# Rotary embedding of the later self-attention groups by swapping partition pairs with DMA instead of a second projection

A Trainium2 kernel in raw Bass, reviewed for correctness before it was run.

## The reference

~~~python
import numpy as np
import jax
import jax.numpy as jnp
def _softmax(x, axis=-1):
    return jax.nn.softmax(x, axis=axis)
def _gelu(x):
    return jax.nn.gelu(x, approximate=True)
def _silu(x):
    return jax.nn.silu(x)
def _sigmoid(x):
    return jax.nn.sigmoid(x)
def _layernorm(x, axis=-1, eps=1e-05):
    m = jnp.mean(x, axis=axis, keepdims=True)
    v = jnp.var(x, axis=axis, keepdims=True)
    return (x - m) / jnp.sqrt(v + eps)
def _scatter_add(tgt, idx, src, axis=0):
    return tgt.at[idx].add(src)
def _segment_sum(src, seg, n):
    return jax.ops.segment_sum(src, seg, n)
kernel_name = 'mk_decoder_preln_d1_seqx_r8_5b6403'
def setup_inputs(seed: int=0):
    np.random.seed(seed)
    _w = jnp.asarray
    def _rec_inputs():
        import jax
        import jax.numpy as jnp
        _rk = jax.random.key(seed)
        x = -0.0002928 + 1 * jax.random.normal(jax.random.fold_in(_rk, 1), (32, 128, 128), jnp.float32)
        _lenS = 128 - jax.random.randint(jax.random.fold_in(_rk, 7), (32,), 0, max(1, 128 // 4) + 1, jnp.int32)
        _lenS2 = 77 - jax.random.randint(jax.random.fold_in(_rk, 8), (32,), 0, max(1, 77 // 4) + 1, jnp.int32)
        _ctx_1024P = jax.random.normal(jax.random.fold_in(_rk, 11), (32, 16, 128), jnp.float32)
        _ctx_1024c = jax.random.dirichlet(jax.random.fold_in(_rk, 511), 0.3 * jnp.ones((16,), jnp.float32), (32, 77))
        _ctx_1024t = jnp.einsum('bsk,bkd->bsd', _ctx_1024c, _ctx_1024P)
        _ctx_1024t = _ctx_1024t * jax.lax.rsqrt(jnp.mean(jnp.square(_ctx_1024t)) + 1e-12) * 0.953939
        ctx_1024 = -1.39393e-06 + 0.999914 * (_ctx_1024t + 0.3 * jax.random.normal(jax.random.fold_in(_rk, 611), (32, 77, 128), jnp.float32))
        return (x, ctx_1024)
    x, ctx_1024 = _rec_inputs()
    def _L0_attn_setup():
        import jax, jax.numpy as jnp
        import numpy as np
        B, L, D, H = (2, 256, 128, 16)
        HD = D // H
        ROPE_BASE = 10000.0
        def _rope(x):
            seq, hd = (x.shape[2], x.shape[3])
            inv_freq = 1.0 / ROPE_BASE ** (jnp.arange(0, hd, 2, dtype=jnp.float32) / hd)
            freqs = jnp.arange(seq, dtype=jnp.float32)[:, None] * inv_freq
            cos = jnp.repeat(jnp.cos(freqs), 2, axis=-1)
            sin = jnp.repeat(jnp.sin(freqs), 2, axis=-1)
            xp = x.reshape(*x.shape[:-1], hd // 2, 2)
            x_rot = jnp.stack([-xp[..., 1], xp[..., 0]], axis=-1).reshape(x.shape)
            return x * cos + x_rot * sin
        key = jax.random.key(seed)
        ks = jax.random.split(key, 9)
        s = 1.0 / np.sqrt(D)
        mk = lambda k: jax.random.normal(k, (D, D), dtype=jnp.float32) * s
        return {'x': jax.random.normal(ks[0], (B, L, D), dtype=jnp.float32), 'Wq': mk(ks[1]), 'bq': jnp.zeros((D,), jnp.float32), 'Wk': mk(ks[2]), 'bk': jnp.zeros((D,), jnp.float32), 'Wv': mk(ks[3]), 'bv': jnp.zeros((D,), jnp.float32), 'Wp': mk(ks[4]), 'bp': jnp.zeros((D,), jnp.float32)}
    _L0_attn_all = _L0_attn_setup()
    _L0_attn_in = {k: v for k, v in _L0_attn_all.items() if k in ('Wq', 'bq', 'Wk', 'bk', 'Wv', 'bv', 'Wp', 'bp')}
    del _L0_attn_all
    def _L0_xattn_setup():
        import jax, jax.numpy as jnp
        import numpy as np
        D_MODEL = 128
        N_HEAD = 16
        D_K = D_MODEL // N_HEAD
        def _split_heads(x):
            B, S, _ = x.shape
            return x.reshape(B, S, N_HEAD, D_K).transpose(0, 2, 1, 3)
        key = jax.random.key(seed)
        ks = jax.random.split(key, 11)
        B, S = (2, 256)
        scale = 1.0 / np.sqrt(D_MODEL)
        inp = {'q': jax.random.normal(ks[0], (B, S, D_MODEL), jnp.float32), 'k': jax.random.normal(ks[1], (B, S, D_MODEL), jnp.float32), 'v': jax.random.normal(ks[2], (B, S, D_MODEL), jnp.float32), 'Wq': jax.random.normal(ks[3], (D_MODEL, D_MODEL), jnp.float32) * scale, 'bq': jnp.zeros((D_MODEL,), jnp.float32), 'Wk': jax.random.normal(ks[4], (D_MODEL, D_MODEL), jnp.float32) * scale, 'bk': jnp.zeros((D_MODEL,), jnp.float32), 'Wv': jax.random.normal(ks[5], (D_MODEL, D_MODEL), jnp.float32) * scale, 'bv': jnp.zeros((D_MODEL,), jnp.float32), 'Wo': jax.random.normal(ks[6], (D_MODEL, D_MODEL), jnp.float32) * scale, 'bo': jnp.zeros((D_MODEL,), jnp.float32)}
        return inp
    _L0_xattn_all = _L0_xattn_setup()
    _L0_xattn_in = {k: v for k, v in _L0_xattn_all.items() if k in ('Wq', 'bq', 'Wk', 'bk', 'Wv', 'bv', 'Wo', 'bo')}
    del _L0_xattn_all
    def _L0_ffn_setup():
        import jax, jax.numpy as jnp
        import numpy as np
        D = 128
        H = 512
        E = 8
        B = 2
        T = 256
        LN_EPS = 1e-05
        def _layer_norm(r, gamma, beta):
            mu = jnp.mean(r, axis=-1, keepdims=True)
            var = jnp.mean(jnp.square(r - mu), axis=-1, keepdims=True)
            return (r - mu) * jax.lax.rsqrt(var + LN_EPS) * gamma + beta
        key = jax.random.key(seed)
        ks = jax.random.split(key, 9)
        s_in = 1.0 / np.sqrt(D)
        s_hid = 1.0 / np.sqrt(H)
        x = jax.random.normal(ks[0], (B, T, D), dtype=jnp.float32)
        Wg = jax.random.uniform(ks[1], (D, E), jnp.float32, -s_in, s_in)
        bg = jax.random.uniform(ks[2], (E,), jnp.float32, -s_in, s_in)
        W1 = jax.random.uniform(ks[3], (E, D, H), jnp.float32, -s_in, s_in)
        b1 = jax.random.uniform(ks[4], (E, H), jnp.float32, -s_in, s_in)
        W2 = jax.random.uniform(ks[5], (E, H, D), jnp.float32, -s_hid, s_hid)
        b2 = jax.random.uniform(ks[6], (E, D), jnp.float32, -s_hid, s_hid)
        gamma = jnp.ones((D,), jnp.float32)
        beta = jnp.zeros((D,), jnp.float32)
        return {'x': x, 'Wg': Wg, 'bg': bg, 'W1': W1, 'b1': b1, 'W2': W2, 'b2': b2, 'gamma': gamma, 'beta': beta}
    _L0_ffn_all = _L0_ffn_setup()
    _L0_ffn_in = {k: v for k, v in _L0_ffn_all.items() if k in ('Wg', 'bg', 'W1', 'b1', 'W2', 'b2', 'gamma', 'beta')}
    del _L0_ffn_all
    return {'x': x, 'ctx_1024': ctx_1024, 'L0_attn_Wq': _L0_attn_in['Wq'], 'L0_attn_bq': _L0_attn_in['bq'], 'L0_attn_Wk': _L0_attn_in['Wk'], 'L0_attn_bk': _L0_attn_in['bk'], 'L0_attn_Wv': _L0_attn_in['Wv'], 'L0_attn_bv': _L0_attn_in['bv'], 'L0_attn_Wp': _L0_attn_in['Wp'], 'L0_attn_bp': _L0_attn_in['bp'], 'L0_xattn_Wq': _L0_xattn_in['Wq'], 'L0_xattn_bq': _L0_xattn_in['bq'], 'L0_xattn_Wk': _L0_xattn_in['Wk'], 'L0_xattn_bk': _L0_xattn_in['bk'], 'L0_xattn_Wv': _L0_xattn_in['Wv'], 'L0_xattn_bv': _L0_xattn_in['bv'], 'L0_xattn_Wo': _L0_xattn_in['Wo'], 'L0_xattn_bo': _L0_xattn_in['bo'], 'L0_ffn_Wg': _L0_ffn_in['Wg'], 'L0_ffn_bg': _L0_ffn_in['bg'], 'L0_ffn_W1': _L0_ffn_in['W1'], 'L0_ffn_b1': _L0_ffn_in['b1'], 'L0_ffn_W2': _L0_ffn_in['W2'], 'L0_ffn_b2': _L0_ffn_in['b2'], 'L0_ffn_gamma': _L0_ffn_in['gamma'], 'L0_ffn_beta': _L0_ffn_in['beta']}
def reference(x, ctx_1024, L0_attn_Wq, L0_attn_bq, L0_attn_Wk, L0_attn_bk, L0_attn_Wv, L0_attn_bv, L0_attn_Wp, L0_attn_bp, L0_xattn_Wq, L0_xattn_bq, L0_xattn_Wk, L0_xattn_bk, L0_xattn_Wv, L0_xattn_bv, L0_xattn_Wo, L0_xattn_bo, L0_ffn_Wg, L0_ffn_bg, L0_ffn_W1, L0_ffn_b1, L0_ffn_W2, L0_ffn_b2, L0_ffn_gamma, L0_ffn_beta):
    import jax
    import jax.numpy as jnp
    def _L0_attn_ref(x, Wq, bq, Wk, bk, Wv, bv, Wp, bp):
        import jax, jax.numpy as jnp
        import numpy as np
        B, L, D, H = (2, 256, 128, 16)
        HD = D // H
        ROPE_BASE = 10000.0
        def _rope(x):
            seq, hd = (x.shape[2], x.shape[3])
            inv_freq = 1.0 / ROPE_BASE ** (jnp.arange(0, hd, 2, dtype=jnp.float32) / hd)
            freqs = jnp.arange(seq, dtype=jnp.float32)[:, None] * inv_freq
            cos = jnp.repeat(jnp.cos(freqs), 2, axis=-1)
            sin = jnp.repeat(jnp.sin(freqs), 2, axis=-1)
            xp = x.reshape(*x.shape[:-1], hd // 2, 2)
            x_rot = jnp.stack([-xp[..., 1], xp[..., 0]], axis=-1).reshape(x.shape)
            return x * cos + x_rot * sin
        b, l, d = x.shape
        to_heads = lambda t: t.reshape(b, l, H, HD).transpose(0, 2, 1, 3)
        q = to_heads(x @ Wq + bq)
        k = to_heads(x @ Wk + bk)
        v = to_heads(x @ Wv + bv)
        q = _rope(q)
        k = _rope(k)
        scores = jnp.einsum('bhic,bhjc->bhij', q, k) / np.sqrt(HD)
        attn = jax.nn.softmax(scores, axis=-1)
        out = jnp.einsum('bhij,bhjc->bhic', attn, v)
        out = out.transpose(0, 2, 1, 3).reshape(b, l, d)
        return out @ Wp + bp
    def _L0_xattn_ref(q, k, v, Wq, bq, Wk, bk, Wv, bv, Wo, bo):
        import jax, jax.numpy as jnp
        import numpy as np
        D_MODEL = 128
        N_HEAD = 16
        D_K = D_MODEL // N_HEAD
        def _split_heads(x):
            B, S, _ = x.shape
            return x.reshape(B, S, N_HEAD, D_K).transpose(0, 2, 1, 3)
        qh = _split_heads(q @ Wq.T + bq)
        kh = _split_heads(k @ Wk.T + bk)
        vh = _split_heads(v @ Wv.T + bv)
        score = jnp.einsum('bhqd,bhkd->bhqk', qh, kh) / jnp.sqrt(jnp.float32(D_K))
        attn = jax.nn.softmax(score, axis=-1)
        out = jnp.einsum('bhqk,bhkd->bhqd', attn, vh)
        B, H, S, Dk = out.shape
        out = out.transpose(0, 2, 1, 3).reshape(B, S, H * Dk)
        return out @ Wo.T + bo
    def _L0_ffn_ref(x, Wg, bg, W1, b1, W2, b2, gamma, beta):
        import jax, jax.numpy as jnp
        import numpy as np
        D = 128
        H = 512
        E = 8
        B = 2
        T = 256
        LN_EPS = 1e-05
        def _layer_norm(r, gamma, beta):
            mu = jnp.mean(r, axis=-1, keepdims=True)
            var = jnp.mean(jnp.square(r - mu), axis=-1, keepdims=True)
            return (r - mu) * jax.lax.rsqrt(var + LN_EPS) * gamma + beta
        logits = jnp.einsum('btd,de->bte', x, Wg) + bg
        top2_vals, top2_idx = jax.lax.top_k(logits, 2)
        scores = jax.nn.softmax(top2_vals, axis=-1)
        onehot = jax.nn.one_hot(top2_idx, E, dtype=x.dtype)
        combine = jnp.einsum('btk,btke->bte', scores, onehot)
        h = jnp.einsum('btd,edh->bteh', x, W1) + b1[None, None]
        h = jax.nn.gelu(h, approximate=False)
        y = jnp.einsum('bteh,ehd->bted', h, W2) + b2[None, None]
        out = jnp.einsum('bted,bte->btd', y, combine)
        return _layer_norm(x + out, gamma, beta)
    x = x + _L0_attn_ref(_layernorm(x, axis=-1), L0_attn_Wq, L0_attn_bq, L0_attn_Wk, L0_attn_bk, L0_attn_Wv, L0_attn_bv, L0_attn_Wp, L0_attn_bp)
    x = x + _L0_xattn_ref(_layernorm(x, axis=-1), ctx_1024, ctx_1024, L0_xattn_Wq, L0_xattn_bq, L0_xattn_Wk, L0_xattn_bk, L0_xattn_Wv, L0_xattn_bv, L0_xattn_Wo, L0_xattn_bo)
    x = x + _L0_ffn_ref(_layernorm(x, axis=-1), L0_ffn_Wg, L0_ffn_bg, L0_ffn_W1, L0_ffn_b1, L0_ffn_W2, L0_ffn_b2, L0_ffn_gamma, L0_ffn_beta)
    return x
_drawn_inputs = setup_inputs
def setup_inputs(seed=0):
    import zlib
    import numpy as np
    out = dict(_drawn_inputs(seed))
    spreads = {'L0_attn_bq': (0.0, 0.561),
     'L0_attn_bk': (0.0, 0.639),
     'L0_attn_bv': (0.0, 0.1),
     'L0_attn_bp': (0.0, 0.1),
     'L0_xattn_bq': (0.0, 0.342),
     'L0_xattn_bk': (0.0, 0.8),
     'L0_xattn_bv': (0.0, 0.1),
     'L0_xattn_bo': (0.0, 0.1),
     'L0_ffn_gamma': (1.0, 0.2),
     'L0_ffn_beta': (0.0, 0.1)}
    factors = {'L0_ffn_bg': 3.588, 'L0_ffn_b1': 8.0, 'L0_ffn_b2': 6.479}
    for name, (base, spread) in spreads.items():
        noise = np.random.default_rng([zlib.crc32(name.encode()), seed]).standard_normal(out[name].shape)
        drawn = base * np.exp(spread * noise) if base else spread * noise
        out[name] = jnp.asarray(drawn.astype(out[name].dtype))
    for name, factor in factors.items():
        out[name] = (out[name] * factor).astype(out[name].dtype)
    return out
~~~

## The kernel before

This version passed the check below.

Parts that the change does not touch are left out, as marked.

~~~python
import concourse.bass as bass
from concourse import mybir
from contextlib import ExitStack
F32 = mybir.dt.float32
F16 = mybir.dt.float16
BF16 = mybir.dt.bfloat16
I32 = mybir.dt.int32
U32 = mybir.dt.uint32
ALU = mybir.AluOpType
ACT = mybir.ActivationFunctionType
AX = mybir.AxisListType
P = 128
SEQS, L, D, LC = 32, 128, 128, 77
H, HD = 16, 8
GS = 4
NG = SEQS // GS
TOK = GS * L
CTOK = GS * LC
NJ, NB = 4, 4
VW = 32
VG = 16
SCALE = 1.0 / 8.0 ** 0.5
EPS = 1e-5
E, HID = 8, 512
NTOK = SEQS * L
TOPK = 2
HC = HID // P
REGION = NTOK + P
ROUND = 8
NT = -(-((NTOK * TOPK) // P + E - 1) // ROUND) * ROUND
TILES = (NTOK * TOPK) // P + E - 1
PAYW = D + 2
SPARE = E * REGION
YROWS = TOPK * NTOK
LAG = 12
AHEAD = 2
RING = 14
XB = 4
SLOTS = SEQS + LAG
NORM = 3
LATE = 43
EARLY = 5
BETA = 3
NA = ((EARLY + 1) * TOK * TOPK - E * (P - 1)) // P // ROUND * ROUND
class Step:
    def __init__(self, at, slot, cross):
        self.at, self.slot, self.cross = at, slot, cross
        self.seq = slot - LAG if cross else slot
        self.group, self.i = self.seq // GS, self.seq % GS
        self.keys = LC if cross else L
def steps_of():
    out = []
    for slot in range(SLOTS):
        if slot < SEQS:
            out.append(Step(len(out), slot, False))
        if slot >= LAG:
            out.append(Step(len(out), slot, True))
    return out
STEPS = steps_of()
NS = len(STEPS)
SELF_STEP = {st.seq: st.at for st in STEPS if not st.cross}
CROSS_STEP = {st.seq: st.at for st in STEPS if st.cross}
def plan():
    items, jobs = {}, {}
    def put(step, turn, name, g):
        items.setdefault((step, turn), []).append((name, g))
    def job(step, what, g):
        jobs.setdefault((step, what), []).append(g)
    for g in range(NG):
        own = SELF_STEP[g * GS + GS - 1]
        if g >= 2:
            free = SELF_STEP[(g - 2) * GS + GS - 1]
            made = free if g >= 4 else 3 * g - 4 if g == 3 else 1
            xnt = made - 1 if g >= 4 else made
            if g == 2:
                job(0, "normed", g)
            else:
                job(xnt - 3, "statistics", g)
                job(xnt - 2, "normed", g)
            put(xnt, 1 if g >= 4 else 0, "xnt", g)
            for k, names in enumerate((("q", "rq"), ("k", "rk"))):
                at, turn = (made, 3) if k and g == 3 else (made + k, 1)
                put(at, turn, names[0], g)
                put(at, turn, names[1], g)
                job(at, "sum", (g, k))
                job(at + 1, "high", (g, k))
                job(at + 2, "low", (g, k))
                job(at + 2, ("park_q", "park_k")[k], g)
            job(made + 2 if g == 3 else made + 3, "spread", g)
            put(free + 3 if g >= 4 else free + 1, 1, "v", g)
        if g + 4 < NG:
            job(own + 2, "load_x", g + 4)
        need = CROSS_STEP[g * GS] - AHEAD
        free = CROSS_STEP[(g - 2) * GS + GS - 1] + 1 if g >= 2 else 0
        asked, keys = min(own + 6, need - 3), min(own + 10, need - 3) if g else 3
        values = min(own + 11, need - 1) if g else 5
        put(own + 4, 1, "x2t", g)
        put(asked, 1, "q2", g)
        put(keys, 2 if keys == asked else 1, "k2", g)
        put(values, 1, "v2", g)
        job(asked, "park_q2", g)
        job(keys, "park_k2", g)
        job(max(asked, free), "spread_q2", g)
        job(max(keys, free), "spread_k2", g)
        job(values, "load_ctx", g + 1)
        last = CROSS_STEP[g * GS + GS - 1]
        if g < BETA:
            job(last + 5, "beta", g)
        if last >= LATE:
            put(last + 3, 1, "x3t", g)
            put(last + 3, 3, "log", g)
            marked = chosen = last + 4
        else:
# ... lines 114 to 130 left out
ITEMS, JOBS = plan()
PROJECTIONS = ("q", "rq", "k", "rk", "v", "q2", "k2", "v2")
def items_at(st, j):
    return ITEMS.get((st.at, j), [])
def jobs_at(step, what):
    return JOBS.get((step, what), [])
FIRST_ITEMS = [("xnt", 0), ("q", 0), ("rq", 0), ("xnt", 1), ("k", 0), ("rk", 0),
               ("q", 1), ("rq", 1), ("k", 1), ("rk", 1), ("v", 0), ("v", 1)]
STEP_ITEMS = [it for st in STEPS for j in range(NJ) for it in items_at(st, j)]
TAIL_ITEMS = [(name, NG - 1) for name in ("x3t", "log", "pos", "cnt")]
ITEM_NO = {it: n for n, it in enumerate(FIRST_ITEMS + STEP_ITEMS)}
TAIL_NO = {it: n for n, it in enumerate(TAIL_ITEMS)}
def item(name, g):
    if (name, g) in TAIL_NO:
        n = TAIL_NO[(name, g)]
# ... lines 146 to 148 left out
def decoder_layer(nc, x, ctx_t, w_self, b_self, bp, w_cross, b_cross, bo, wg, bg, w1, b1, w2, b2,
# ... lines 150 to 152 left out
    with stack:
        def sb(name, shape, dt=F32):
            return stack.enter_context(nc.sbuf_tensor(name, shape, dt))
        def pb(name, shape, dt=F32):
            return stack.enter_context(nc.psum_tensor(name, shape, dt))
        def sem(name):
            return stack.enter_context(nc.semaphore(name))
        x_rows = x.rearrange("(g i) l d -> l g i d", i=GS)
        out_rows = out.rearrange("s l d -> l s d")
        routed = nc.dram_tensor("routed", (SPARE + P, PAYW), F32, kind="Internal").ap()
        expert_out = nc.dram_tensor("expert_out", (YROWS + P, D), F32, kind="Internal").ap()
        def parts_in_dram(name, width):
            return nc.dram_tensor(name, (2, P, width), F16, kind="Internal").ap()
# ... lines 166 to 205 left out
        FAR = (2, 3)
# ... lines 207 to 288 left out
        FC = 4
        CHUNKS = SEQS // FC
        CHUNK = TOPK * FC * D
# ... lines 292 to 297 left out
        S = [pb(f"S{i}", [P, 512]) for i in range(2)]
        ST = [pb(f"ST{i}", [P, 512]) for i in range(2)]
        AV = pb("AV", [P, 512])
        SM = pb("SM", [P, 512])
        W = [pb(f"W{i}", [P, 512]) for i in range(2)]
        BANKS = W + ST
        SUM = (S[0], S[1], ST[0], ST[1], AV, SM, W[0], W[1])
        SUMS, MAXT = AV[:, 0:2 * L], AV[:, 2 * L:2 * L + 64].bitcast(BF16)
        PROJ, TURNED, ROWS = SM[:, 0:D], SM[:, 0:2 * L], SM[:, 0:L]
# ... lines 307 to 337 left out
        s_w = [sem(f"s_w{i}") for i in range(4)]
        s_wf = [sem(f"s_wf{i}") for i in range(4)]
        s_bvb = sem("s_bvb")
        s_cbp = sem("s_cbp")
        s_raw1 = sem("s_raw1")
        s_st1 = sem("s_st1")
        s_nrm1 = sem("s_nrm1")
        s_raw2 = sem("s_raw2")
        s_nrm2 = sem("s_nrm2")
        s_rden = sem("s_rden")
        s_sum = sem("s_sum")
        s_rhi = sem("s_rhi")
        s_route = sem("s_route")
        s_k2hi = sem("s_k2hi")
        s_q2hi = sem("s_q2hi")
        s_xn1 = sem("s_xn1")
        s_parts = sem("s_parts")
        s_x1 = sem("s_x1")
        s_xn2 = sem("s_xn2")
        s_gap = sem("s_gap")
        s_gexp = sem("s_gexp")
        s_edges = sem("s_edges")
        s_pay = sem("s_pay")
        s_rowid = sem("s_rowid")
        s_counted = sem("s_counted")
# ... lines 363 to 372 left out
        WARM = 12
# ... lines 374 to 380 left out
        DIRECT = {"q": 1, "k": 1, "q2": 0, "k2": 0}
        ROW_BANKS = (S[0], S[1], ST[0], ST[1], AV, SM, S[0], S[1])
        FIRST_SCORES = ((ST[0], ST[1], S[0], S[1]), (SM, ST[0], ST[1], S[0]))
# ... lines 384 to 388 left out
        def wait_alone(eng, s, value):
            eng.compute_val(value)
            eng.wait_ge(s_ready, 1)
            eng.wait_ge(s, value)
        def expert_turns(eng, turn, between):
            for i in range(-3, NA - ROUND + 1):
                if i <= ROUND:
# ... lines 396 to 405 left out
        ON_POOL = (1, 3)
        LAST = CHUNKS - 1
# ... lines 408 to 410 left out
        def times_gamma(eng, first, seqs, s):
            r3 = xn3all[:, first * D:(first + seqs) * D].rearrange("p (s d) -> p s d", d=D)
            eng.tensor_tensor(r3, r3, gammar[:, :].unsqueeze(1).to_broadcast([P, seqs, D]), ALU.mult).then_inc(s, 1)
        s_wts = sem("s_wts")
        s_cnt = sem("s_cnt")
# ... lines 416 to 448 left out
        FIRST = ((bself[:, :], b_self), (cosb[:, :], cos_t), (sinb[:, :], sin_t))
        SELECT = ((selq, sel_q), (selk, sel_k)) + tuple((bqk[32 * b:32 * b + 32, :], by_row(b_self, 5, b)) for b in range(NB))
        CONSTS = (
# ... lines 452 to 456 left out
        LATER = (
# ... lines 458 to 462 left out
        SET_STEPS = 9
        C3 = 9
        B2C = 8
        FIRST_IDLE = 6
        EARLY_WARM = 8
        block = stack.enter_context(nc.Block())
        @block.sync
        def _(sp):
# ... lines 471 to 488 left out
            def load_ctx(g):
                bank, c = item("v2", g - 1)
                sp.wait_ge(s_w[bank], c)
                sp.dma_start(ctxb[:, :], ctx_t[:, g * CTOK:(g + 1) * CTOK]).then_inc(s_ctx, 16)
            def park(name, dram, parts, g):
                if g > DIRECT[name]:
                    sp.wait_ge(s_rep[name], 16 * 4 * (g - DIRECT[name]))
                sp.dma_start(dram.rearrange("h p n -> p h n"), parts).then_inc(s_park[name], 16)
            def spread(name, dram, rows, g, first, before=None):
                sp.wait_ge(s_park[name], 16 * (g + 1 - DIRECT[name]))
                if before is not None:
                    for k in range(2):
                        sp.wait_ge(s_st[k], NJ // 2 * (before + 1))
                for c in range(4):
                    h = c // 2 if first else c % 2
                    sp.dma_start(rows[c::4, :, :], dram[h].rearrange("(b i) n -> i b n", b=NB)).then_inc(s_rep[name], 16)
            def own_before(g):
                if g < GS:
                    return None
                return SELF_STEP[(g - (4 if g < 6 else 2)) * GS + GS - 1]
            def cross_before(g):
                return CROSS_STEP[(g - 2) * GS + GS - 1] if g >= 2 else None
            def park_q(g):
                sp.wait_ge(s_parts, 2 * g + 1)
                park("q", q_parts, rpart[:, 0, :, :], g)
            def park_k(g):
                sp.wait_ge(s_parts, 2 * g + 2)
                park("k", k_parts, rpart[:, 1, :, :], g)
            def spread_q(g):
                spread("q", q_parts, rows_of(g)[0], g, True, own_before(g))
            def spread_k(g):
                spread("k", k_parts, rows_of(g)[1], g, False, own_before(g))
            def park_q2(g):
                bank, c = item("q2", g)
                sp.wait_ge(s_wf[bank], c)
                park("q2", q2_parts, q2part[:, :, :], g)
            def park_k2(g):
                bank, c = item("k2", g)
                sp.wait_ge(s_wf[bank], c)
                park("k2", k2_parts, k2part[:, :, :], g)
            def spread_q2(g):
                spread("q2", q2_parts, q2s[:, g % 2, :, :], g, True, cross_before(g))
            def spread_k2(g):
                spread("k2", k2_parts, k2s[:, g % 2, :, :], g, False, cross_before(g))
            sp.dma_start(ctxb[:, :], ctx_t[:, 0:CTOK]).then_inc(s_ctx, 16)
            sp.dma_start(edges[:, :], tile_edge).then_inc(s_edges, 16)
# ... lines 535 to 540 left out
            for n in range(NS):
                for g in jobs_at(n, "park_q"):
                    park_q(g)
                for g in jobs_at(n, "park_k"):
                    park_k(g)
                for g in jobs_at(n, "park_q2"):
                    park_q2(g)
                for g in jobs_at(n, "park_k2"):
                    park_k2(g)
                for g in jobs_at(n, "spread"):
                    spread_q(g)
                    spread_k(g)
                for g in jobs_at(n, "spread_q2"):
                    spread_q2(g)
                for g in jobs_at(n, "spread_k2"):
                    spread_k2(g)
                for g in jobs_at(n, "load_ctx"):
                    if g < NG:
                        load_ctx(g)
                for g in jobs_at(n, "load_x"):
                    load_x(g)
                if n == 20:
                    for k in range(2):
                        sp.wait_ge(s_st[k], NJ // 2 * (SELF_STEP[(FAR[-1] + 1) * GS - 1] + 1))
                if 20 <= n < 20 + E:
                    weights(n - 20)
            sp.wait_ge(s_filler, 16)
            sp.dma_start(routed[SPARE:SPARE + P, :], filler[:, :]).then_inc(s_fill, 16)
            for g in (EARLY - 1, EARLY):
                wait_scattered(sp, g)
            sp.wait_ge(s_tab, 1)
            def load(m, c):
                row = sp.value_load(tab[0:1, 1, bass.ds(m * ROUND + c, 1)], min_val=0, max_val=SPARE)
                sp.dma_start(xr[:, c, :], routed[bass.ds(row, P), :]).then_inc(s_xr[c], 16)
# ... lines 575 to 615 left out
        def _(pe):
# ... lines 617 to 646 left out
            def shifted(st, m, beside):
# ... lines 648 to 650 left out
                if beside and m == 0:
                    rows_there(beside)
                    if beside.at == AHEAD:
                        pe.wait_ge(s_max, NJ * AHEAD)
                def part(j, b):
                    rows = slice(32 * j, 32 * j + 32)
                    return rows, ST[j % 2][0:st.keys, b * L:(b + 1) * L]
# ... lines 658 to 718 left out
            def work(name, g):
                bank, c = item(name, g)
                w = BANKS[bank]
                if c > 1:
                    pe.wait_ge(s_wf[bank], c - 1)
                if name == "xnt":
                    pe.wait_ge(s_xn1, g * GS + GS)
                    for i in range(GS):
                        last = tr(w[:, i * L:(i + 1) * L], normed_of(g)[:, i, :], idf[:, :])
                elif name in ("q", "rq", "k", "rk"):
                    fb, fc = item("xnt", g)
                    pe.wait_ge(s_wf[fb], fc)
                    weights = wqk
                    if g == 0:
# ... lines 733 to 755 left out
                elif name == "q2":
                    fb, fc = item("x2t", g)
                    pe.wait_ge(s_wf[fb], fc)
                    last = mm(w[:, :], wqk2[:, 0, :], x2t[:, :], start=True, stop=True)
                elif name == "x3t":
# ... lines 761 to 763 left out
                elif name == "log":
                    fb, fc = item("x3t", g)
                    pe.wait_ge(s_wf[fb], fc)
                    if g == 0:
                        pe.wait_ge(s_later, 16 * len(LATER))
# ... lines 769 to 786 left out
                last.then_inc(s_w[bank], 1)
            def dense(n, bank):
                some = onesr[:, :, :].rearrange("p b c -> p (b c)")
                for _ in range(n):
# ... lines 791 to 819 left out
            def picked(k):
                pe.wait_ge(s_parts, k + 1)
                for b in range(NB):
                    n = NB * k + b
# ... lines 824 to 853 left out
            for bank in range(2):
                pe.wait_ge(s_wf[bank], (len(ITEM_NO) + 1 - bank) // 2)
            pe.wait_ge(s_tab, 1)
            pe.wait_ge(s_wts, 16 * 2 * E)
            experts = {}
            def expert_of(m, c):
                if c not in experts:
                    experts[c] = pe.value_load(tab[0:1, 3, bass.ds(m * ROUND + c, 1)], min_val=0, max_val=(E - 1) * D)
                return experts[c]
            def turn(m, c, has):
                if c == 1:
                    experts.clear()
# ... lines 866 to 883 left out
                if has(-1):
                    n, k = m * ROUND + c - 1, (c - 1) % 2
                    e = expert_of(m, c - 1)
                    pe.wait_ge(s_gelu, n + 1)
                    if isinstance(m, int) and n == 0:
                        pe.wait_ge(s_ot, NS)
                    if isinstance(m, int) and n == 1:
                        pe.wait_ge(s_res, NS)
                    if has(-3):
                        pe.wait_ge(s_yw, n - 1)
                    o = (AV, SM)[k][:, 0:D]
                    mm(o, three_ones[0:96, :], b2c[0:96, bass.ds(e, D)], start=True, stop=False)
                    for q in range(HC):
                        last = mm(o, ht[:, (c - 1) % 4, q, :], w2s[:, bass.ds(e * (HID // D) + q * D, D)],
                                  start=False, stop=(q == HC - 1))
                    last.then_inc(s_y, 1)
            def between(i):
                if i < 0:
                    dense(4, ST[1][:, :])
                if i == -3:
                    sums_turned(STEPS[-1])
                if i == -1:
                    rows_turned(STEPS[-1])
                if i == 0:
                    projected(STEPS[-1])
                if i == 4:
                    work("x3t", NG - 1)
                if i == 5:
                    work("log", NG - 1)
                if i == 9:
                    work("pos", NG - 1)
                    work("cnt", NG - 1)
            pe.wait_ge(s_b2c, B2C)
            expert_turns(pe, turn, between)
            pe.wait_ge(s_yw, TILES)
            dense(34, W[0][:, :])
            for m in range(2):
                at = slice(m * FC // 2 * D, (m + 1) * FC // 2 * D)
# ... lines 922 to 933 left out
        def _(act):
# ... lines 935 to 940 left out
            def exps(st, j):
                act.wait_ge(s_st[j % 2], NJ // 2 * st.at + j // 2 + 1)
                if st.at and j % 2 == 0:
                    act.wait_ge(s_av, 2 * (st.at - 1) + j // 2 + 1)
                act.activation(prob[0:st.keys, j, :], ST[j % 2][0:st.keys, :], ACT.Exp, scale=SCALE).then_inc(s_exp, 1)
            def maxima_out(st):
                act.wait_ge(s_maxt, st.at + 1)
# ... lines 948 to 956 left out
                    act.wait_ge(s_proj, st.at)
                move(onormt[:, :], ROWS, s_onormt)
            def high_part(g, k):
                act.wait_ge(s_sum, 2 * g + k + 1)
                if g == 1:
                    act.wait_ge(s_picked, NB * (k + 1))
                if g > 1:
                    act.wait_ge(s_park["q" if k == 0 else "k"], 16 * (g - 1))
                act.activation(rpart[:, k, 0, :], ra[:, k, :], ACT.Copy).then_inc(s_rhi, 1)
            def work(name, g):
                bank, c = item(name, g)
                w = BANKS[bank]
                if name in ("q", "rq", "k", "rk", "log", "pos", "cnt"):
                    return
                act.wait_ge(s_w[bank], c)
                if name == "xnt":
                    move(turned_of(g)[:, :], w[:, :], s_wf[bank])
                elif name == "v":
                    move(va[:, g % 2, VG:].rearrange("p (n c) -> p n c", c=VW)[:, :, 0:HD],
                         w[:, :].rearrange("p (n c) -> p n c", c=HD), s_wf[bank])
                elif name == "k2":
                    if g:
                        act.wait_ge(s_park["k2"], 16 * g)
                    act.activation(k2part[:, 0, :], w[:, 0:CTOK], ACT.Identity, bias=bqk2[:, 1:2]).then_inc(s_k2hi, 1)
                elif name == "v2":
                    if g == 0:
                        act.wait_ge(s_set2, 4)
                    move(va2[0:LC, g % 2, VG:].rearrange("p (n c) -> p n c", c=VW)[:, :, 0:HD],
                         w[0:LC, :].rearrange("p (n c) -> p n c", c=HD), s_wf[bank])
                elif name == "x2t":
                    move(x2t[:, :], w[:, :], s_wf[bank])
                elif name == "q2":
                    if g:
                        act.wait_ge(s_park["q2"], 16 * g)
                    act.activation(q2part[:, 0, :], w[:, :], ACT.Identity, bias=bqk2[:, 0:1]).then_inc(s_q2hi, 1)
                elif name == "x3t":
                    move(xn3t[:, :], w[:, :], s_wf[bank])
                    act.activation(pay[:, g % 2, :, 1, 0:D], pay[:, g % 2, :, 0, 0:D], ACT.Copy).then_inc(s_copy, 1)
            def gate(g):
# ... lines 996 to 1051 left out
            act.wait_ge(s_tab, 1)
            def turn(m, c, has):
                if has(1):
                    n, k = m * ROUND + c + 1, (c + 1) % 2
# ... lines 1056 to 1073 left out
            for i in range(SEQS):
                if i % FC == 0:
                    act.wait_ge(s_rsfm, i // FC + 1)
                act.activation(xn3all[:, i * D:(i + 1) * D], summed(i), ACT.Identity,
                               bias=rsf[:, 1, i:i + 1], scale=rsf[:, 0, i:i + 1]).then_inc(s_norm, 1)
        @block.vector
        def _(dve):
            V = nc.vector
# ... lines 1082 to 1089 left out
            def normed_group(g):
                dve.wait_ge(s_nrm1, g * 2 + 2)
                for i in range(GS):
                    V.tensor_scalar(normed_of(g)[:, i, :], xin[:, g % XB, i, :], mv1[:, g % 2, i, 0:1], rs1[:, g % 2, i:i + 1],
                                    ALU.subtract, ALU.mult).then_inc(s_xn1, 1)
            def maxima(st, p):
                dve.wait_ge(s_S[p % 2], NJ // 2 * st.at + p // 2 + 1)
# ... lines 1097 to 1101 left out
            def norm_rows(st):
# ... lines 1103 to 1108 left out
                V.tensor_tensor(onorm[:, :, :], o[:, :, 0:HD],
                                rden[:, :].unsqueeze(2).to_broadcast([P, H, HD]), ALU.mult).then_inc(s_onorm, 1)
            def row_of(st):
                return x2all[:, st.seq * D:(st.seq + 1) * D] if st.cross else x1[:, st.seq % RING, :]
# ... lines 1113 to 1123 left out
                n = st.at
                dve.wait_ge(s_res, n + 1)
                V.bn_stats(st2[:, n % 2, :], row_of(st)).then_inc(s_raw2, 1)
                if n >= 2:
                    dve.wait_ge(s_xn2, n - 1)
                dve.wait_ge(s_raw2, n + 1)
                V.bn_aggr(mv2[:, n % 2, :], st2[:, n % 2, :]).then_inc(s_x1, 1)
            def work(name, g):
                bank, c = item(name, g)
                w = BANKS[bank]
                w3 = w[:, :].rearrange("p (i l) -> p i l", i=GS)
                if name in ("q", "rq", "k", "rk"):
                    n = ("q", "rq", "k", "rk").index(name)
                    table, to = (sinb, rb) if n % 2 else (cosb, ra)
                    dve.wait_ge(s_w[bank], c)
                    if n % 2 == 0 and g:
                        dve.wait_ge(s_parts, 2 * (g - 1) + n // 2 + 1)
                    V.scalar_tensor_tensor(
                        to[:, n // 2, :].rearrange("p (i l) -> p i l", i=GS), w3, (bqk if g else bself)[:, n:n + 1],
                        table[:, :].unsqueeze(1).to_broadcast([P, GS, L]), ALU.add, ALU.mult).then_inc(s_wf[bank], 1)
                elif name == "k2":
                    dve.wait_ge(s_k2hi, g + 1)
                    V.scalar_tensor_tensor(k2part[:, 1, :], w[:, 0:CTOK], bqk2[:, 1:2], k2part[:, 0, :],
                                           ALU.add, ALU.subtract).then_inc(s_wf[bank], 1)
                elif name == "q2":
                    dve.wait_ge(s_q2hi, g + 1)
                    V.scalar_tensor_tensor(q2part[:, 1, :], w[:, :], bqk2[:, 0:1], q2part[:, 0, :],
                                           ALU.add, ALU.subtract).then_inc(s_wf[bank], 1)
                elif name == "log":
                    choose(g, w, bank, c)
                elif name == "pos":
                    place(g, w, bank, c)
                elif name == "cnt":
                    dve.wait_ge(s_w[bank], c)
                    V.tensor_copy(counts[:, :], w[0:1, 0:E]).then_inc(s_wf[bank], 1)
                    dve.wait_ge(s_wf[bank], c)
            def turned(g, k):
                for name in (("q", "rq"), ("k", "rk"))[k]:
                    bank, c = item(name, g)
                    dve.wait_ge(s_wf[bank], c)
                V.tensor_tensor(ra[:, k, :], ra[:, k, :], rb[:, k, :], ALU.add).then_inc(s_sum, 1)
            CHOOSE = 2 * GS + 2
            def routed_step(g, n, ins, alone=False, wait=True):
                ins.then_inc(s_route, 1)
                if wait and alone:
                    dve.wait_ge(s_route, g * CHOOSE + n)
                elif wait:
                    dve.wait_ge(s_route, g * CHOOSE + n)
            def choose(g, w, bank, c):
                dve.wait_ge(s_w[bank], c)
                V.tensor_tensor(lg[:, :, :], w[:, 0:GS * E].rearrange("p (i e) -> p i e", e=E),
                                bgrow[:, :].unsqueeze(1).to_broadcast([P, GS, E]), ALU.add).then_inc(s_wf[bank], 1)
                dve.wait_ge(s_wf[bank], c)
                for i in range(GS):
                    routed_step(g, i + 1, V.max(top[:, i, :], lg[:, i, :]), alone=True, wait=(i == GS - 1))
# ... lines 1179 to 1189 left out
            PLACE = 4
            def place(g, w, bank, c):
# ... lines 1192 to 1202 left out
                did(V.reciprocal(own[:, :, 0, D], gden[:, :]))
                V.tensor_tensor(own[:, :, 1, D], gexp[:, :], own[:, :, 0, D], ALU.mult).then_inc(s_rowid, 1)
                V.tensor_copy(own[:, :, :, D + 1].bitcast(I32), rowid[:, g * GS:(g + 1) * GS, :]).then_inc(s_rowid, 1)
                dve.wait_ge(s_w[bank], c)
                V.tensor_tensor(slot[:, :, :], w[:, 0:GS * E].rearrange("p (i e) -> p i e", e=E),
                                ebaser.unsqueeze(1).to_broadcast([P, GS, E]), ALU.add).then_inc(s_wf[bank], 1)
                dve.wait_ge(s_wf[bank], c)
                did(V.tensor_tensor(picked[:, :, :, :], hot[:, :, :, :],
                                    slot[:, :, :].unsqueeze(2).to_broadcast([P, GS, TOPK, E]), ALU.mult))
# ... lines 1212 to 1253 left out
            NB_ = NT - NA
# ... lines 1255 to 1282 left out
            def step(st):
                after, before, last = near(st, AHEAD), near(st, -1), near(st, -2)
                if after:
                    maxima(after, 0)
                    maxima(after, 1)
                for g in jobs_at(st.at, "mark"):
                    mark(g)
                if st.at == COUNTED + 1:
# ... lines 1291 to 1294 left out
                background(st, 0)
                for g in jobs_at(st.at, "statistics"):
                    statistics(g)
                background(st, 1)
                if last:
                    residual(last)
                if after:
                    maxima(after, 2)
                    maxima(after, 3)
                if before:
                    norm_rows(before)
                if last:
                    residual_statistics(last)
                for g in jobs_at(st.at, "normed"):
                    normed_group(g)
                background(st, 2)
                background(st, 3)
                if st.at == COUNTED:
                    whole_tiles()
                if st.at == COUNTED + 1:
                    take_tiles()
                    first_owners()
            COUNTED = CROSS_STEP[EARLY * GS + GS - 1] + 5
            def background(st, j):
                for name, g in items_at(st, j):
                    work(name, g)
            statistics(0)
            statistics(1)
# ... lines 1323 to 1326 left out
            for g in range(2):
                if g:
                    dve.wait_ge(s_select, 16 * len(SELECT))
                for k, names in enumerate((("q", "rq"), ("k", "rk"))):
                    for name in names:
                        work(name, g)
# ... lines 1333 to 1346 left out
            def expert_of(m, c):
                if c not in experts:
                    experts[c] = dve.value_load(tab[0:1, 3, bass.ds(m * ROUND + c, 1)], min_val=0, max_val=(E - 1) * D)
                return experts[c]
            def turn(m, c, has):
                if c == 1:
                    experts.clear()
# ... lines 1354 to 1365 left out
                if has(-1):
# ... lines 1367 to 1370 left out
                    V.scalar_tensor_tensor(yw[:, (c - 1) % 4, :], (AV, SM)[k][:, 0:D], xr[:, r, D:D + 1], xr[:, r, 0:D],
                                           ALU.mult, ALU.add).then_inc(s_yw, 1)
            def add_beta(g):
                at = slice(g * GS * D, (g + 1) * GS * D)
                r = x2all[:, at].rearrange("p (s d) -> p s d", d=D)
                V.tensor_tensor(r, r, betar[:, :].unsqueeze(1).to_broadcast([P, GS, D]), ALU.add).then_inc(s_xb2, 1)
            def between(i):
                if i == -3:
# ... lines 1379 to 1406 left out
            def chunk_statistics(n):
                for i in range(n * FC, (n + 1) * FC):
                    dve.wait_ge(s_add, n + 2 if n or i >= FC // 2 else 1)
                    V.bn_stats(stf[:, i, :], summed(i)).then_inc(s_rawf, 1)
                dve.wait_ge(s_rawf, (n + 1) * FC)
# ... lines 1412 to 1414 left out
            def part_out(n, first, seqs):
                nonlocal gammas
                at = slice(first * D, (first + seqs) * D)
                if n in ON_POOL:
                    dve.wait_ge(s_gam[1], ON_POOL.index(n) + 1)
                else:
                    dve.wait_ge(s_norm, first + seqs)
# ... lines 1422 to 1441 left out
        def _(pool):
            G = nc.gpsimd
# ... lines 1444 to 1466 left out
            def set_up_values(k):
                G.memset(va2[:, k, :], 0.0).then_inc(s_set2, 1)
                pool.wait_ge(s_set2, 2 * k + 1)
                G.memset(va2[:, k, VG:].rearrange("p (n c) -> p n c", c=VW)[:, :, HD], 1.0).then_inc(s_set2, 1)
            def norm_group(g):
                pool.wait_ge(s_st1, g * GS + GS)
                if g:
                    pool.wait_ge(s_nrm1, g * 2)
                G.tensor_scalar(ve1[:, :], mv1[:, g % 2, :, 1], EPS, None, ALU.add).then_inc(s_nrm1, 1)
                pool.wait_ge(s_nrm1, g * 2 + 1)
                G.tensor_tensor(rs1[:, g % 2, :], ve1[:, :], half[:, :], ALU.pow).then_inc(s_nrm1, 1)
            def turned(g, k):
                for name in (("q", "rq"), ("k", "rk"))[k]:
                    bank, c = item(name, g)
                    pool.wait_ge(s_wf[bank], c)
                G.tensor_tensor(ra[:, k, :], ra[:, k, :], rb[:, k, :], ALU.add).then_inc(s_sum, 1)
            def low_part(g, k):
                pool.wait_ge(s_rhi, 2 * g + k + 1)
                G.tensor_tensor(rpart[:, k, 1, :], ra[:, k, :], rpart[:, k, 0, :], ALU.subtract).then_inc(s_parts, 1)
            def bias_part(n):
                if n == 0:
                    pool.wait_ge(s_later, 16 * len(LATER))
                    G.tensor_tensor(below[:, :], idf[:, 32:33], idf[:, 64:65], ALU.add).then_inc(s_b2c, 1)
                else:
                    pool.wait_ge(s_b2c, n)
                if n in (1, 4, 7):
                    G.tensor_copy(b2c[:, :], b2row).then_inc(s_b2c, 1)
                if n in (2, 5):
                    G.tensor_scalar(b2gone, b2c[:, :], below[:, :] if n == 2 else idf[:, 64:65], None, ALU.mult).then_inc(s_b2c, 1)
                if n in (3, 6):
                    G.tensor_tensor(b2row, b2row, b2gone, ALU.subtract).then_inc(s_b2c, 1)
            def bias_values():
                pool.wait_ge(s_const, 16 * len(CONSTS))
                G.tensor_scalar(bvb[:, 0, :], idf[:, :], 0.0, bself[:, 4:5], ALU.mult, ALU.add).then_inc(s_bvb, 1)
                G.tensor_scalar(bvb[:, 1, :], idf[:, :], 0.0, bcross[:, 2:3], ALU.mult, ALU.add).then_inc(s_bvb, 1)
            def bias_rows():
                n = 0
# ... lines 1504 to 1517 left out
            def norm_instance(st):
# ... lines 1519 to 1525 left out
                if not st.cross:
                    G.tensor_scalar(xn2[:, st.seq % (2 * GS), :], x1[:, st.seq % RING, :], mean, rs2[:, :],
                                    ALU.subtract, ALU.mult).then_inc(s_xn2, 1)
                else:
                    g = st.group
# ... lines 1531 to 1534 left out
                    G.tensor_scalar(pay[:, st.group % 2, st.i, 0, 0:D], x2all[:, st.seq * D:(st.seq + 1) * D], mean, rs2[:, :],
                                    ALU.subtract, ALU.mult).then_inc(s_xn2, 1)
            def count(g):
                bank, c = item("pos", g)
                pool.wait_ge(s_wf[bank], c)
                G.tensor_tensor(gsum[:, :, :], hotb[:, 0:2, :], hotb[:, 2:4, :], ALU.add).then_inc(s_counted, 1)
                for k in range(2):
# ... lines 1542 to 1556 left out
            def add_beta(g):
# ... lines 1558 to 1560 left out
                r = x2all[:, at].rearrange("p (s d) -> p s d", d=D)
                G.tensor_tensor(r, r, betar[:, :].unsqueeze(1).to_broadcast([P, GS, D]), ALU.add).then_inc(s_xb, 1)
            def step(st):
                n = st.at
# ... lines 1565 to 1608 left out
            norm_instance(STEPS[-1])
            def turn(m, c, has):
                if has(-1):
                    at = c - 1
# ... lines 1613 to 1633 left out
            def inverse_deviations(n):
                at = slice(n * FC, (n + 1) * FC)
                pool.wait_ge(s_stf, (n + 1) * FC)
                G.tensor_scalar(rsf[:, 1, at], mvf[:, at, 1], 4 * EPS, None, ALU.add).then_inc(s_rsf, 1)
                G.tensor_scalar(nmf[:, at], mvf[:, at, 0], -1.0, None, ALU.mult).then_inc(s_nmean, 1)
                pool.wait_ge(s_rsf, 2 * n + 1)
                G.tensor_tensor(rsf[:, 0, at], rsf[:, 1, at], halff[:, at], ALU.pow).then_inc(s_rsf, 1)
                pool.wait_ge(s_rsf, 2 * n + 2)
                pool.wait_ge(s_nmean, n + 1)
                G.tensor_tensor(rsf[:, 1, at], nmf[:, at], rsf[:, 0, at], ALU.mult).then_inc(s_rsfm, 1)
            for n in range(CHUNKS + 1):
                if n < CHUNKS:
# ... lines 1646 to 1649 left out
ARRAYS = ("x", "ctx_t", "w_self", "b_self", "bp", "w_cross", "b_cross", "bo", "wg", "bg", "w1", "b1", "w2", "b2",
# ... lines 1651 to 1703 left out
def kernel(**inputs):
# ... lines 1705 to 1709 left out
    args = [nc.dram_tensor(n, a.shape, _mybir.dt.from_np(a.dtype), kind="ExternalInput").ap() for n, a in arrays.items()]
    args.append(nc.dram_tensor("out", (SEQS, L, D), F32, kind="ExternalOutput").ap())
# ... lines 1712 to 1714 left out
~~~

## The change

For groups 4 to 7 the kernel drops the extra "rq" and "rk" projections. ScalarE moves the biased q or k from PSUM into `rb`, and two DMAs on the SP queue copy odd partitions of `rb` to even partitions of `ra` and the reverse. VectorE then multiplies `ra` by the sine table and `rb` by the cosine table, and the existing GpSimd add combines them. This takes matmuls off TensorE and PSUM reads off VectorE; the sum, high, low, park and spread jobs move one step later to make room.

~~~diff
--- before.py
+++ after.py
@@ -40,8 +40,9 @@
 NORM = 3
 LATE = 43
 EARLY = 5
 BETA = 3
+SWAP = 4
 NA = ((EARLY + 1) * TOK * TOPK - E * (P - 1)) // P // ROUND * ROUND
 class Step:
     def __init__(self, at, slot, cross):
         self.at, self.slot, self.cross = at, slot, cross
@@ -80,14 +81,19 @@
             put(xnt, 1 if g >= 4 else 0, "xnt", g)
             for k, names in enumerate((("q", "rq"), ("k", "rk"))):
                 at, turn = (made, 3) if k and g == 3 else (made + k, 1)
                 put(at, turn, names[0], g)
-                put(at, turn, names[1], g)
+                if g < SWAP:
+                    put(at, turn, names[1], g)
+                else:
+                    job(at, "swap", (g, k))
+                    at += 1
+                    job(at, "rotate", (g, k))
                 job(at, "sum", (g, k))
                 job(at + 1, "high", (g, k))
                 job(at + 2, "low", (g, k))
                 job(at + 2, ("park_q", "park_k")[k], g)
-            job(made + 2 if g == 3 else made + 3, "spread", g)
+            job(made + 2 if g == 3 else made + 3 if g < SWAP else made + 4, "spread", g)
             put(free + 3 if g >= 4 else free + 1, 1, "v", g)
         if g + 4 < NG:
             job(own + 2, "load_x", g + 4)
         need = CROSS_STEP[g * GS] - AHEAD
@@ -346,8 +352,10 @@
         s_nrm2 = sem("s_nrm2")
         s_rden = sem("s_rden")
         s_sum = sem("s_sum")
         s_rhi = sem("s_rhi")
+        s_swap = sem("s_swap")
+        s_rot = sem("s_rot")
         s_route = sem("s_route")
         s_k2hi = sem("s_k2hi")
         s_q2hi = sem("s_q2hi")
         s_xn1 = sem("s_xn1")
@@ -507,8 +515,14 @@
                     return None
                 return SELF_STEP[(g - (4 if g < 6 else 2)) * GS + GS - 1]
             def cross_before(g):
                 return CROSS_STEP[(g - 2) * GS + GS - 1] if g >= 2 else None
+            def swap(g, k):
+                bank, c = item(("q", "k")[k], g)
+                sp.wait_ge(s_wf[bank], c)
+                sp.wait_ge(s_parts, 2 * (g - 1) + k + 1)
+                sp.dma_start(ra[0::2, k, :], rb[1::2, k, :]).then_inc(s_swap, 16)
+                sp.dma_start(ra[1::2, k, :], rb[0::2, k, :]).then_inc(s_swap, 16)
             def park_q(g):
                 sp.wait_ge(s_parts, 2 * g + 1)
                 park("q", q_parts, rpart[:, 0, :, :], g)
             def park_k(g):
@@ -558,8 +572,10 @@
                     if g < NG:
                         load_ctx(g)
                 for g in jobs_at(n, "load_x"):
                     load_x(g)
+                for g, k in jobs_at(n, "swap"):
+                    swap(g, k)
                 if n == 20:
                     for k in range(2):
                         sp.wait_ge(s_st[k], NJ // 2 * (SELF_STEP[(FAR[-1] + 1) * GS - 1] + 1))
                 if 20 <= n < 20 + E:
@@ -898,9 +914,9 @@
                                   start=False, stop=(q == HC - 1))
                     last.then_inc(s_y, 1)
             def between(i):
                 if i < 0:
-                    dense(4, ST[1][:, :])
+                    dense(2, ST[1][:, :])
                 if i == -3:
                     sums_turned(STEPS[-1])
                 if i == -1:
                     rows_turned(STEPS[-1])
@@ -965,12 +981,16 @@
                 act.activation(rpart[:, k, 0, :], ra[:, k, :], ACT.Copy).then_inc(s_rhi, 1)
             def work(name, g):
                 bank, c = item(name, g)
                 w = BANKS[bank]
-                if name in ("q", "rq", "k", "rk", "log", "pos", "cnt"):
+                if name in ("rq", "rk", "log", "pos", "cnt") or name in ("q", "k") and g < SWAP:
                     return
                 act.wait_ge(s_w[bank], c)
-                if name == "xnt":
+                if name in ("q", "k"):
+                    k = ("q", "k").index(name)
+                    act.wait_ge(s_sum, 2 * (g - 1) + k + 1)
+                    act.activation(rb[:, k, :], w[:, :], ACT.Identity, bias=bqk[:, 2 * k:2 * k + 1]).then_inc(s_wf[bank], 1)
+                elif name == "xnt":
                     move(turned_of(g)[:, :], w[:, :], s_wf[bank])
                 elif name == "v":
                     move(va[:, g % 2, VG:].rearrange("p (n c) -> p n c", c=VW)[:, :, 0:HD],
                          w[:, :].rearrange("p (n c) -> p n c", c=HD), s_wf[bank])
@@ -1132,8 +1152,10 @@
                 bank, c = item(name, g)
                 w = BANKS[bank]
                 w3 = w[:, :].rearrange("p (i l) -> p i l", i=GS)
                 if name in ("q", "rq", "k", "rk"):
+                    if g >= SWAP:
+                        return
                     n = ("q", "rq", "k", "rk").index(name)
                     table, to = (sinb, rb) if n % 2 else (cosb, ra)
                     dve.wait_ge(s_w[bank], c)
                     if n % 2 == 0 and g:
@@ -1156,8 +1178,13 @@
                 elif name == "cnt":
                     dve.wait_ge(s_w[bank], c)
                     V.tensor_copy(counts[:, :], w[0:1, 0:E]).then_inc(s_wf[bank], 1)
                     dve.wait_ge(s_wf[bank], c)
+            def rotate(g, k):
+                dve.wait_ge(s_swap, 32 * (2 * (g - SWAP) + k + 1))
+                for part, table in ((ra, sinb), (rb, cosb)):
+                    p3 = part[:, k, :].rearrange("p (i l) -> p i l", i=GS)
+                    V.tensor_tensor(p3, p3, table[:, :].unsqueeze(1).to_broadcast([P, GS, L]), ALU.mult).then_inc(s_rot, 1)
             def turned(g, k):
                 for name in (("q", "rq"), ("k", "rk"))[k]:
                     bank, c = item(name, g)
                     dve.wait_ge(s_wf[bank], c)
@@ -1306,8 +1333,10 @@
                 if last:
                     residual_statistics(last)
                 for g in jobs_at(st.at, "normed"):
                     normed_group(g)
+                for g, k in jobs_at(st.at, "rotate"):
+                    rotate(g, k)
                 background(st, 2)
                 background(st, 3)
                 if st.at == COUNTED:
                     whole_tiles()
@@ -1475,11 +1504,14 @@
                 G.tensor_scalar(ve1[:, :], mv1[:, g % 2, :, 1], EPS, None, ALU.add).then_inc(s_nrm1, 1)
                 pool.wait_ge(s_nrm1, g * 2 + 1)
                 G.tensor_tensor(rs1[:, g % 2, :], ve1[:, :], half[:, :], ALU.pow).then_inc(s_nrm1, 1)
             def turned(g, k):
-                for name in (("q", "rq"), ("k", "rk"))[k]:
-                    bank, c = item(name, g)
-                    pool.wait_ge(s_wf[bank], c)
+                if g >= SWAP:
+                    pool.wait_ge(s_rot, 2 * (2 * (g - SWAP) + k + 1))
+                else:
+                    for name in (("q", "rq"), ("k", "rk"))[k]:
+                        bank, c = item(name, g)
+                        pool.wait_ge(s_wf[bank], c)
                 G.tensor_tensor(ra[:, k, :], ra[:, k, :], rb[:, k, :], ALU.add).then_inc(s_sum, 1)
             def low_part(g, k):
                 pool.wait_ge(s_rhi, 2 * g + k + 1)
                 G.tensor_tensor(rpart[:, k, 1, :], ra[:, k, :], rpart[:, k, 0, :], ALU.subtract).then_inc(s_parts, 1)
~~~

## The check

The check is the build for the chip, then a run in the instruction-level simulator with its race detector on. The run must end, and the outputs must be finite and agree with the reference within bounds. The ways it can end:

A. it passes
B. a data race: two accesses to the same memory (SBUF, PSUM or DRAM) that nothing orders, a PSUM bank conflict among them
C. a semaphore race: a wait that different increments can meet, or an increment or clear that is not ordered with a wait and can change what the wait sees
D. deadlock or hang: instructions wait on each other for ever, whether the build finds the cycle, the simulator stops, or the run times out
E. NaN or inf turns up in an output or on the way
F. wrong values: finite, but they differ from the reference by more than the check allows
G. a read of memory that was never written or still holds another tile's data, or an access out of bounds
H. the build refuses the kernel: no space, an operand or instruction that the hardware rules do not allow, or a check of the builder such as low-precision accumulation
I. the chip stops the program with an error

## The review, before the run

**Semaphore `s_swap` (least trusted).** Each `swap(g, k)` issues two DMAs, each with `.then_inc(s_swap, 16)`. Each `rotate(g, k)` waits `s_swap >= 32 * (2 * (g - SWAP) + k + 1)`. One semaphore serves both q and k.

For g = 4, `made` is 11. SP issues `swap(4, 0)` at n = 11 and `swap(4, 1)` at n = 12. Before the second pair SP waits only on `s_wf[bank]` for the k item and on `s_parts >= 8`.
- `s_parts >= 8` is the low part of group 3, long done.
- The `s_wf` increment is ScalarE's move of k, which waits on `s_w[bank]` and `s_sum >= 8`, again group 3.

Nothing in this chain waits for the q pair to land. Only VectorE waits on `s_swap`, late in its step 12. The k move at turn 1 of step 12 does not depend on that wait.

Four DMAs can therefore be in flight on `s_swap`. The wait for 32 can be met by one q DMA and one k DMA, or by a mix of partial engine increments. The Trainium skill's DMA page says completion is not FIFO per issuing engine and asks for one semaphore per in-flight slot. If the wait passes early, VectorE multiplies parts of `ra[:, 0, :]` not yet written and overwrites `rb[:, 0, :]` while a DMA still reads it.

The same holds for g = 5 (n = 18, 19), g = 6 (26, 27) and g = 7 (34, 35). At n = 26 and 27 the weight loads share the queue.

The older code avoids this. `s_park` and `s_rep` are per name, and `park` waits for the whole previous spread. `s_xr[c]` is per slot.

Across groups the order holds: SP passes `park_k(g)`, which waits `s_parts >= 2g + 2`, before `swap(g + 1, 0)`.

**`rb`.** ScalarE writes it after `s_sum >= 2 * (g - 1) + k + 1`, so the previous add has read it. SP waits on `s_wf` before its DMAs read it. Safe apart from `s_swap`.

**`ra`.** The swap waits on `s_parts` of the previous group's same half. That follows the low part, which follows `s_rhi`. Safe apart from `s_swap`.

**`s_rot`.** VectorE makes two increments per rotate, in order. GpSimd waits for 2, 4, and so on. Safe.

**`s_w`, `s_wf`, banks.** Eight items leave the plan, so the final even/odd bank counts still fit. Each `s_wf` increment follows its `s_w`, and TensorE waits for c - 1, so ScalarE and VectorE increments alternate in a fixed order. VectorE skips q and k from group 4 on; ScalarE takes exactly those. No bank is read and written at once.

**Order of jobs.** For g = 4: q 11, k 12, rotate and sum 12 and 13, high 13 and 14, low and park 14 and 15, spread 15. Scores need group 4's rows around step 18. The other groups keep a similar margin. `swap` comes after the older jobs of the same n, and none of those needs a later rotate. No cycle found.

**VectorE's lost waits on `s_w`.** Reuse of the normed tiles is still ordered, through `s_S` and through swap and rotate.

**Shapes and rules.** `ra[0::2, k, :]` steps partitions in dim 0 only, as `rows[c::4, :, :]` already does. Bias columns 0 and 2 match the old indices for q and k. The broadcast multiply has valid shapes. The two DMAs cover all partitions of the half, so nothing is left unwritten.

**Numerics.** The swap is exact but does not negate. It is right only if `sin_t` carries the alternating sign and pairs sit on adjacent partitions. The tables serve both `bself` and `bqk` row orders, which suggests pairs stay together. The host packing of the sign is not shown, so some risk of wrong values remains.

**`dense(2, ...)`.** It only shortens filler matmuls.

Chances: A 27%, B 7%, C 48%, D 3%, E 1%, F 10%, G 1%, H 2%, I 1%.

Forecast: C

## The result

The version failed with a semaphore race.

~~~text
SemaphoreRace: DVE (I-14086) waits for semaphore $154 s_swap >= 32, which can be met by SP (I-159) (incremented it to 16), SP (I-160) (incremented it to 32) and also by SP (I-163) (incremented it to 48), SP (I-164) (incremented it to 64): on hardware the wait may pass after either.
~~~

## The repair

A later version passed the same check. Against the failing version:

~~~diff
--- before.py
+++ after.py
@@ -347,19 +347,19 @@
         s_cbp = sem("s_cbp")
         s_raw1 = sem("s_raw1")
         s_st1 = sem("s_st1")
         s_nrm1 = sem("s_nrm1")
         s_raw2 = sem("s_raw2")
         s_nrm2 = sem("s_nrm2")
         s_rden = sem("s_rden")
         s_sum = sem("s_sum")
         s_rhi = sem("s_rhi")
-        s_swap = sem("s_swap")
+        s_swap = [sem(f"s_swap{k}") for k in range(2)]
         s_rot = sem("s_rot")
         s_route = sem("s_route")
         s_k2hi = sem("s_k2hi")
         s_q2hi = sem("s_q2hi")
         s_xn1 = sem("s_xn1")
         s_parts = sem("s_parts")
         s_x1 = sem("s_x1")
         s_xn2 = sem("s_xn2")
         s_gap = sem("s_gap")
@@ -514,20 +514,20 @@
                 if g < GS:
                     return None
                 return SELF_STEP[(g - (4 if g < 6 else 2)) * GS + GS - 1]
             def cross_before(g):
                 return CROSS_STEP[(g - 2) * GS + GS - 1] if g >= 2 else None
             def swap(g, k):
                 bank, c = item(("q", "k")[k], g)
                 sp.wait_ge(s_wf[bank], c)
                 sp.wait_ge(s_parts, 2 * (g - 1) + k + 1)
-                sp.dma_start(ra[0::2, k, :], rb[1::2, k, :]).then_inc(s_swap, 16)
-                sp.dma_start(ra[1::2, k, :], rb[0::2, k, :]).then_inc(s_swap, 16)
+                sp.dma_start(ra[0::2, k, :], rb[1::2, k, :]).then_inc(s_swap[k], 16)
+                sp.dma_start(ra[1::2, k, :], rb[0::2, k, :]).then_inc(s_swap[k], 16)
             def park_q(g):
                 sp.wait_ge(s_parts, 2 * g + 1)
                 park("q", q_parts, rpart[:, 0, :, :], g)
             def park_k(g):
                 sp.wait_ge(s_parts, 2 * g + 2)
                 park("k", k_parts, rpart[:, 1, :, :], g)
             def spread_q(g):
                 spread("q", q_parts, rows_of(g)[0], g, True, own_before(g))
             def spread_k(g):
@@ -1174,19 +1174,19 @@
                 elif name == "log":
                     choose(g, w, bank, c)
                 elif name == "pos":
                     place(g, w, bank, c)
                 elif name == "cnt":
                     dve.wait_ge(s_w[bank], c)
                     V.tensor_copy(counts[:, :], w[0:1, 0:E]).then_inc(s_wf[bank], 1)
                     dve.wait_ge(s_wf[bank], c)
             def rotate(g, k):
-                dve.wait_ge(s_swap, 32 * (2 * (g - SWAP) + k + 1))
+                dve.wait_ge(s_swap[k], 32 * (g - SWAP + 1))
                 for part, table in ((ra, sinb), (rb, cosb)):
                     p3 = part[:, k, :].rearrange("p (i l) -> p i l", i=GS)
                     V.tensor_tensor(p3, p3, table[:, :].unsqueeze(1).to_broadcast([P, GS, L]), ALU.mult).then_inc(s_rot, 1)
             def turned(g, k):
                 for name in (("q", "rq"), ("k", "rk"))[k]:
                     bank, c = item(name, g)
                     dve.wait_ge(s_wf[bank], c)
                 V.tensor_tensor(ra[:, k, :], ra[:, k, :], rb[:, k, :], ALU.add).then_inc(s_sum, 1)
             CHOOSE = 2 * GS + 2
~~~

## Why

**The fault.** One semaphore, `s_swap`, counts the DMA pairs of both halves, q (k = 0) and k (k = 1). The lines are the two `.then_inc(s_swap, 16)` in `swap` and `dve.wait_ge(s_swap, 32 * (2 * (g - SWAP) + k + 1))` in `rotate`.

**The numbers.** Group 4 is the first to swap, since `SWAP = 4`.
- In SP's order, `swap(4, 0)` brings the count to 16 and 32, and `swap(4, 1)` to 48 and 64.
- `rotate(4, 0)` waits for 32 * (0 + 0 + 1) = 32.
- These are the five values in the message: the wait of 32, the first pair at 16 and 32, the second at 48 and 64.

**Why nothing orders the second pair after the wait.** `swap(4, 1)` on SP waits for two things.
- The first is `s_wf[bank]` of the k item. That is ScalarE's move into `rb[:, 1, :]`, which waits for `s_w` and for `s_sum >= 2 * 3 + 1 + 1 = 8`, the last sum of group 3.
- The second is `s_parts >= 8`, the last low part of group 3.

Neither follows from the q pair landing or from VectorE passing its wait. Four DMAs can be in flight on one count, so 32 does not say that the first two have finished.

By reading, the q waits of groups 5, 6 and 7 (96, 160, 224) have the same hole; the message names only the first. The k waits do not have it. Before the next group's `swap(g + 1, 0)`, SP passes `park_k(g)`, whose `s_parts >= 2g + 2` follows that group's k rotate.

**The repair.** `s_swap` becomes a list of two, `swap` increments `s_swap[k]`, and `rotate` waits for `s_swap[k] >= 32 * (g - SWAP + 1)`. All three edits are needed together.

The next pair on `s_swap[0]` after `swap(4, 0)` is now `swap(5, 0)`. It waits for `s_parts >= 2 * 4 + 0 + 1 = 9`, and this chain leads there:
- `s_parts` 9 is `low_part(4, 0)`, which waits for `s_rhi >= 9`;
- `high_part(4, 0)` waits for `s_sum >= 9`;
- `turned(4, 0)` on GpSimd waits for `s_rot >= 2`;
- `s_rot` 2 comes from the two multiplies of `rotate(4, 0)`, which stand after its wait.

For the k half, `swap(5, 1)` waits for `s_parts >= 10` and the chain is the same. So only the wanted pair can fill each wait. The two DMAs of a pair still share a count, but the wait takes their full sum of 32.

This is a cure, not a silenced check: a wait now implies that the data it guards has landed. The repair leaves the rest of the change as it was: the job shift in `plan`, ScalarE's move of q and k, `s_rot`, and `dense(2, ...)`. With them unchanged the repaired version passed.

**Not settled.** The run does not show wrong data, nor how often the early pass would happen. It stopped at the race.

## On a chip

Yes, it can do harm. The Trainium skill's DMA page says each participating engine posts its own increment, and that two DMAs in flight on one semaphore let early completions of the later one fill the count of the earlier, with stale data seen on trn2. Here VectorE could then scale parts of `ra[:, 0, :]` that have not landed, or overwrite `rb[:, 0, :]` while a DMA reads it; how likely that is at these sizes is not shown.

## The review in hindsight

The review was right, in cause and in letter. The deciding step was to take what SP waits for before the second pair and compute it: "`s_parts >= 8` is the low part of group 3, long done", and `s_sum >= 8`, "again group 3". That led to "Nothing in this chain waits for the q pair to land."

It also separated the pair within a group from the step across groups, where `park_k(g)` gives the order. The same test applied to the repair shows why one semaphore per half is enough.

One looseness: "The same holds for g = 5 (n = 18, 19), g = 6 (26, 27) and g = 7 (34, 35)" does not say outright that only the q waits are exposed, though its own `park_k` argument gives that. Its doubt about the sign in `sin_t` was fair with the host packing left out; the repaired version passed without a change there.

## What to carry to other kernels

When a change adds DMAs that count on one semaphore for several buffers, take each wait and find the next increment after the ones it wants. Then follow what the issuing engine waits for before that increment; if the chain leads back neither through that wait nor through the landing of the wanted transfers, the wait can be met by the wrong transfer. DMAs issued in order on one queue need not complete in order, so a running total short of the full sum over the transfers in flight does not say which of them has landed. One semaphore per buffer leaves the same hole where that buffer's next transfer can start before its last one has landed, so check that chain too.
